# A change to a kernel

A Trainium2 kernel in Tile. Each change is traced through the code before it is run; then its result is given, and at the end why.

## The inputs

From the reference program:

~~~python
kernel_name = 'mk_conv_preact_d4_conv_nhwc128_8b66a7'
~~~

The reference program's inputs, by name, type and shape:

~~~text
x: float32 [4, 128, 128, 128]
L0_conv_w_off: float32 [72, 128]
L0_conv_b_off: float32 [72]
L0_conv_w_def: float32 [128, 128, 3, 3]
L1_conv_W: float32 [9, 128, 128]
L2_conv_Wself: float32 [128, 128]
L2_conv_Wm: float32 [128, 128]
L2_conv_Wk: float32 [128, 128]
L3_conv_norm_g: float32 [128]
L3_conv_norm_b: float32 [128]
L3_conv_left_w: float32 [128, 128]
L3_conv_left_b: float32 [128]
L3_conv_right_w: float32 [128, 128]
L3_conv_right_b: float32 [128]
L3_conv_lgate_w: float32 [128, 128]
L3_conv_lgate_b: float32 [128]
L3_conv_rgate_w: float32 [128, 128]
L3_conv_rgate_b: float32 [128]
L3_conv_ogate_w: float32 [128, 128]
L3_conv_ogate_b: float32 [128]
L3_conv_onorm_g: float32 [128]
L3_conv_onorm_b: float32 [128]
L3_conv_to_out_w: float32 [128, 128]
L3_conv_to_out_b: float32 [128]
~~~

## The kernel

This version passes the check below. Parts that the changes do not touch are left out, as marked.

~~~python
from contextlib import ExitStack
from functools import partial
from itertools import chain
import concourse.bass as bass
import concourse.tile as tile
from concourse import mybir
from concourse.masks import make_identity
from concourse._compat import with_exitstack
F32 = mybir.dt.float32
I32 = mybir.dt.int32
BF16 = mybir.dt.bfloat16
AF = mybir.ActivationFunctionType
ALU = mybir.AluOpType
AX = mybir.AxisListType
PSUM = bass.MemoryType.PSUM
DRAM = bass.MemoryType.DRAM
P = 128
B = 4
S = 128
NG = 4
NK = 9
NL = NK * NG
CG = P // NG
GS = 4
NGN = P // GS
PADW = S + 2
GN_EPS = 1e-5
LN_EPS = 1e-5
TAPS = 9
NQ = 4
DQ = P // NQ
# ... lines 32 to 38 stand in the diff
NSPLIT = 3
NPART = 2 * NSPLIT
OW = S + 4
OH = S + 6
NROW = OH * OW
class Consts:
    pass
def make_consts(nc, pool):
    c = Consts()
    c.ident = pool.tile([P, P], F32, name="ident")
    make_identity(nc, c.ident)
    c.ones = pool.tile([P, P], F32, name="ones")
    nc.vector.memset(c.ones, 1.0)
# ... lines 52 to 58 left out
    nc.gpsimd.affine_select(
        out=gview, in_=gview, pattern=[[-GS, NGN], [0, GS]], compare_op=ALU.is_ge,
        fill=0.0, base=0, channel_multiplier=1,
    )
    nc.gpsimd.affine_select(
        out=gview, in_=gview, pattern=[[GS, NGN], [0, GS]], compare_op=ALU.is_ge,
# ... lines 65 to 69 left out
def scale_shift(nc, c, pool, mean, var, tag):
# ... lines 71 to 75 left out
    nc.vector.tensor_scalar(t, mean, s, -1.0, ALU.mult, ALU.mult)
    return std, s, t
def gn_free(nc, c, work, keep, psum, stats, tag):
    n = stats.shape[2]
# ... lines 80 to 88 left out
    nc.vector.tensor_tensor(d, d, d, ALU.mult)
# ... lines 90 to 102 left out
def gn_part(nc, c, work, keep, psum, stats, tag, bank, shift=None):
    mv = work.tile([P, 2], F32, name="gp_mv")
    nc.vector.bn_aggr(mv, stats.rearrange("p n s -> p (n s)"))
    if shift is not None:
# ... lines 107 to 113 left out
    nc.vector.tensor_tensor(d, d, d, ALU.mult)
# ... lines 115 to 120 left out
def gn_steps(nc, c, work, keep, psum, stats, tag, got):
    n = stats.shape[2]
    mv = work.tile([P, NGN, 2], F32, name="gf_mv")
    for g in range(NGN):
        nc.vector.bn_aggr(mv[:, g, :], stats[:, g, :, :].rearrange("p n s -> p (n s)", n=n))
        if g % 8 == 7:
            yield
# ... lines 128 to 130 left out
    yield
    nc.tensor.matmul(mean_bc, lhsT=c.mean, rhs=mcol, start=True, stop=True)
    yield
    d = work.tile([P, NGN], F32, name="gf_d")
    nc.vector.tensor_tensor(d, mcol, mean_bc, ALU.subtract)
    nc.vector.tensor_tensor(d, d, d, ALU.mult)
# ... lines 137 to 140 left out
    yield
# ... lines 142 to 147 left out
    yield
    mvp = work.tile([P, 2], F32, name="gf_mvp")
    nc.vector.tensor_copy(mvp, col)
    yield
    got.extend(scale_shift(nc, c, keep, mvp[:, 0:1], mvp[:, 1:2], tag))
    yield
def deform_layer(tc, c, small, x, w_off, b_off, w_def, x1, tabs, offs):
    nc = tc.nc
    RC = 16
    RP = 8
    RO = 4
    NROWS = 1 + NG * NPART
    NB = RY * PADW
# ... lines 161 to 195 stand in the diff
                    for after, factors in ((-1, (-1, 1, 0)), (0, (1, -2, 1)), (1, (0, 1, 0))):
# ... lines 197 to 208 stand in the diff
                            elif f:
# ... lines 210 to 222 stand in the diff
                nc.vector.memset(t, 0.0)
                for q in range(4):
                    nc.vector.memset(t[32 * q : 32 * q + 1], 1.0)
                return t
            parts_of = [moving(f"parts_of_{i}", 6, RY) for i in range(3)]
            last = moving("parts_of_last", 2, 1)
            zrow = prep.tile([NXB, 2 * SX * P], F32, name="zrow")
            nc.vector.memset(zrow, 0.0)
            zoff = prep.tile([NL * NSPLIT, 2, 4 * OW], BF16, name="zoff")
            nc.vector.memset(zoff, 0.0)
            for b in range(B):
                t = tabs[b].rearrange("x (r s) c -> x r s c", s=SX)
                nc.scalar.dma_start(
                    t[0:NXB, 0:2].rearrange("x r s c -> x (r s c)"), zrow
                )
                nc.scalar.dma_start(
                    t[0:NXB, S + 2 : S + 3].rearrange("x r s c -> x (r s c)"), zrow[:, 0 : SX * P]
                )
                for r0 in range(0, S, NXB - 1):
                    for xb, s0, n in ((0, 0, 2), (NXB - 1, 2, RX)):
                        nc.scalar.dma_start(
                            t[xb : xb + 1, 2 + r0 : 1 + r0 + NXB, s0 : s0 + n].rearrange(
                                "x r s c -> (x r) (s c)"
                            ),
                            zrow[0 : NXB - 1, 0 : n * P],
                        )
                o = offs[b].rearrange("(p h) c -> p h c", p=NL * NSPLIT)
                for h in range(2):
                    o2 = o[:, 2 * h : 2 * h + 2]
                    nc.scalar.dma_start(o2[:, :, 0 : 2 * OW], zoff[:, :, 0 : 2 * OW])
                    nc.scalar.dma_start(o2[:, :, (S + 2) * OW :], zoff)
        keep = ctx.enter_context(tc.tile_pool(name="l0keep", bufs=2))
# ... lines 255 to 263 stand in the diff
        def count_of(b, stats):
            for r in range(S // RC):
                for h in range(2):
                    xc = one.tile([P, RC, S // 2], F32, name="xhalf")
                    nc.sync.dma_start(
                        xc, x[b, :, r * RC : (r + 1) * RC, h * S // 2 : (h + 1) * S // 2]
                    )
                    for _ in range(4):
                        yield
                    for g in range(NGN // 2):
                        nc.vector.bn_stats(
                            stats[:, h * NGN // 2 + g, r, :], xc[:, :, g * GS : (g + 1) * GS]
                        )
# ... lines 277 to 284 stand in the diff
        def scales_of(b, stats):
            got = []
            yield from gn_steps(nc, c, one, keep, ps_g, stats, "x", got)
            _, s, t = got
            across = ps_g.tile([2 * NL, 2, P], F32, name="st_ps", tag="gn_ps")
            for i, v in enumerate((s, t)):
                diag = one.tile([P, P], F32, name=f"diag_{i}")
                nc.vector.tensor_scalar(diag, c.ident, v, None, ALU.mult)
                nc.tensor.matmul(
                    across[:, i], lhsT=c.ones[:, 0 : 2 * NL], rhs=diag, start=True, stop=True
                )
            yield
            st = keep.tile([2 * NL, 2, P], F32, name="st")
            nc.vector.tensor_copy(st, across)
            koff = keep.tile([2 * NL, S], F32, name="koff")
            nc.vector.tensor_scalar(koff, st[:, 1], wsum, boff, ALU.mult, ALU.add)
            scales[b] = (s, t, st, koff)
            yield
        loaded = {}
        def load_group(n):
            if n not in loaded and n < B * S // RO:
                b, y = n * RO // S, n * RO % S
                loaded[n] = three.tile([P, RO, S], F32, name="xin")
                nc.sync.dma_start(loaded[n], x[b, :, y : y + RO, :])
        def prepared(b, y0):
            s, t, st, koff = scales[b]
            table = tabs[b].rearrange("x (r s) c -> x r s c", s=SX)
            for h in range(0, RP, RO):
                n = (b * S + y0 + h) // RO
# ... lines 314 to 316 left out
                xc = loaded.pop(n)
                if h == 0:
                    rows = one.tile([P, 2 * RO, P], F32, name="rows")
                pt = ps_g.tile([P, RO, P], F32, name="img_ps", tag="gn_ps")
                for i in range(RO):
                    nc.tensor.transpose(pt[:, i], xc[:, i, :], c.ident)
                yield
                nc.scalar.activation(rows[:, h : h + RO], pt, AF.Identity, bias=t, scale=s)
                if h + RO == RP:
                    for q in range(RX):
                        src = rows[q:S:RX]
                        for x0, at in ((0, q + 2), (1, q - 2)):
                            if at >= 0:
                                nc.sync.dma_start(
                                    table[x0 : x0 + NXB - 1, 2 + y0 : 2 + y0 + RP, at, :], src
                                )
                yield
                po = ps_g.tile([2 * NL, RO, S], F32, name="off_ps", tag="gn_ps")
                nc.tensor.matmul(po, lhsT=woff, rhs=xc, start=True, stop=True)
                yield
                off = one.tile([2 * NL, RO, S], F32, name="off")
                nc.vector.tensor_tensor(
                    off, po, st[:, 0].unsqueeze(1).to_broadcast([2 * NL, RO, S]), ALU.mult
# ... lines 340 to 343 left out
                yield
                flat = off.rearrange("p r c -> p (r c)")
                rest = one.tile([2 * NL, RO, S], F32, name="rest")
                left = off
                for i in range(NSPLIT):
                    part = parts[:, i, h : h + RO, 2 : S + 2]
                    nc.scalar.copy(part, left)
# ... lines 351 to 354 left out
                    if i + 1 < NSPLIT:
                        nc.gpsimd.tensor_tensor(rest, left, part, ALU.subtract)
                        left = rest
                    nc.vector.scalar_tensor_tensor(
                        parts[:, NSPLIT + i, h : h + RO, 2 : S + 2], off, 0.0, part,
                        ALU.is_gt, ALU.mult,
                    )
                    yield
            at = (y0 + 2) * OW
            nc.sync.dma_start(
                offs[b].rearrange("(l n) c -> l n c", n=NPART)[:, :, at : at + RP * OW],
                parts.rearrange("l n r c -> l n (r c)"),
            )
            ready[b] = y0 + RP
        def load_parts(t, b, j, rows, taps):
            for d in range(2):
                for kx in range(3):
                    p0 = 64 * (1 - d) + 32 * (kx // 2) + 1
                    k0 = kx % 2 * len(taps)
                    first = ((d * 3 + taps[0]) * 3 + kx) * NG * NPART
                    nc.sync.dma_start(
                        t[p0 : p0 + NROWS - 1, k0 : k0 + len(taps)].rearrange(
                            "p k r c -> p k (r c)"
                        ),
                        bass.AP(
                            offs[b].tensor,
                            offs[b].offset
                            + first * NROW + (RY * j + 2 - taps[0]) * OW + 2 - kx,
                            [[NROW, NROWS - 1], [3 * NG * NPART * NROW - OW, len(taps)],
                             [1, rows * OW]],
                        ),
                    )
        def load_offsets(b, j):
            t = parts_of[(b * NYB + j) % 3]
            load_parts(t, b, j, RY, (0, 1, 2))
            if j + 1 == NYB:
# ... lines 391 to 454 stand in the diff
            y = y0
            while y < y1:
                r = y % RC
                if r == 0:
                    chunk[b] = two.tile([P, RC, S], F32, name="x1c")
                n = min(RC - r, y1 - y)
                nc.vector.scalar_tensor_tensor(
                    chunk[b][:, r : r + n, :], pc[:, y - y0 : y - y0 + n, :], 0.0,
                    xr[:, y - y0 : y - y0 + n, :], ALU.max, ALU.add,
                )
                y += n
                if y % RC == 0:
                    to_count.extend(
                        (stats[:, g, y // RC - 1, :], chunk[b][:, :, g * GS : (g + 1) * GS])
                        for g in range(NGN)
                    )
                    nc.sync.dma_start(x1[b, :, y - RC : y, :], chunk[b])
# ... lines 472 to 500 stand in the diff
        beside = {"now": None, "norms": [], "rows": 0, "count": iter(())}
        def x1_norm(b, stats):
            got = []
            yield from gn_steps(nc, c, one, small, ps_g, stats, f"x1_{b}", got)
            norms[b] = got[1:]
        def counting(b):
            stats = one.tile([P, NGN, S // RC, 6], F32, name="stats0")
            yield from count_of(b, stats)
            beside["norms"].append(scales_of(b, stats))
        def step():
            if beside["now"] is None:
                b, y0 = divmod(beside["rows"], S)
                if beside["norms"]:
                    beside["now"] = beside["norms"].pop(0)
                elif b < B and b in scales:
                    beside["now"] = prepared(b, y0)
                    beside["rows"] += RP
                else:
                    return False
            try:
                next(beside["now"])
            except StopIteration:
                beside["now"] = None
            return True
        def need(b, row):
            while ready[b] <= min(row, S - 1):
# ... lines 527 to 546 stand in the diff
                b, j = blocks[n]
                need(b, RY * j + 2)
                rows_in[n] = load_offsets(b, j)
        order = {getattr(mybir.EngineType, e) for e in ("PE", "Activation", "DVE", "Pool", "SP")}
        ctx.enter_context(tc.manual_schedule(engines=order))
        stats = one.tile([P, NGN, S // RC, 6], F32, name="stats0")
        for n in range(3):
            load_group(n)
        count_at_once(0, stats)
        for _ in scales_of(0, stats):
            pass
        load_row(0)
        load_row(1)
# ... lines 560 to 593 stand in the diff
                if not (j == 0 and i == 0):
                    next(beside["count"], None)
                elif b + 1 < B:
                    beside["count"] = counting(b + 1)
            for _ in convs:
                pass
            if j == 0:
                if b:
                    count(len(to_count))
# ... lines 603 to 624 stand in the diff
        beside["norms"].append(x1_norm(B - 1, stats))
        while step():
            pass
        ends = wp.tile([2 * NL, 2], F32, name="ends")
        nc.vector.tensor_reduce(ends[:, 0:1], ranges[:, 0], AX.X, ALU.max)
        nc.vector.tensor_reduce(ends[:, 1:2], ranges[:, 1], AX.X, ALU.min)
        most = wp.tile([2 * NL, 1], F32, name="most")
        nc.vector.scalar_tensor_tensor(most, ends[:, 1:2], -1.0, ends[:, 0:1], ALU.mult, ALU.max)
        most_ps = ps_g.tile([1, 2 * NL], F32, name="most_ps", tag="gn_ps")
        nc.tensor.matmul(
            most_ps, lhsT=most, rhs=c.ident[0 : 2 * NL, 0 : 2 * NL], start=True, stop=True
        )
        row = wp.tile([1, 1], F32, name="most_row")
# ... lines 638 to 642 left out
def deform_general(tc, c, norms, x, w_off, b_off, w_def, x1, imgs):
    nc = tc.nc
    RC = 16
    RB = 4
    YB = 8
    with ExitStack() as ctx:
        wp = ctx.enter_context(tc.tile_pool(name="l0w", bufs=1))
        keep = ctx.enter_context(tc.tile_pool(name="l0keep", bufs=2))
        one = ctx.enter_context(tc.tile_pool(name="l0one", bufs=1))
        two = ctx.enter_context(tc.tile_pool(name="l0two", bufs=2))
        three = ctx.enter_context(tc.tile_pool(name="l0three", bufs=3))
        ps_g = ctx.enter_context(tc.tile_pool(name="l0ps_g", bufs=1, space=PSUM))
        ps_i = ctx.enter_context(tc.tile_pool(name="l0ps_i", bufs=1, space=PSUM))
        ps_o = ctx.enter_context(tc.tile_pool(name="l0ps_o", bufs=1, space=PSUM))
        ps_t = ctx.enter_context(tc.tile_pool(name="l0ps_t", bufs=3, space=PSUM))
        ps_c = ctx.enter_context(tc.tile_pool(name="l0ps_c", bufs=2, space=PSUM))
        woff = wp.tile([P, 2 * NL], F32, name="woff")
        nc.scalar.dma_start(woff, w_off)
        wdef = wp.tile([P, NK, P], F32, name="wdef")
        nc.scalar.dma_start(wdef, w_def)
        base = wp.tile([P, 2, 3, 3, NG], F32, name="base")
        basei = wp.tile([P, 2, 3, 3, NG], I32, name="basei")
        nc.gpsimd.iota(
            basei[:, 0], pattern=[[1, 3], [0, 3], [0, NG]], base=0, channel_multiplier=0
        )
        nc.gpsimd.iota(
            basei[:, 1], pattern=[[0, 3], [1, 3], [0, NG]], base=0, channel_multiplier=1
# ... lines 670 to 672 left out
        boff = wp.tile([P, 2 * NL], F32, name="boff")
        nc.scalar.dma_start(boff, b_off.partition_broadcast(P))
        nc.vector.tensor_tensor(base, base, boff, ALU.add)
        rowi = wp.tile([P, S], I32, name="rowi")
        nc.gpsimd.iota(rowi, pattern=[[1, S]], base=0, channel_multiplier=0)
        row = wp.tile([P, S], F32, name="row")
        nc.vector.tensor_copy(row, rowi)
        groupi = wp.tile([P, NK, NG], I32, name="groupi")
        nc.gpsimd.iota(
            groupi, pattern=[[0, NK], [PADW, NG]], base=0, channel_multiplier=0
        )
        group = wp.tile([P, NK, NG], F32, name="group")
# ... lines 685 to 688 left out
        wsum = wp.tile([P, 2 * NL], F32, name="wsum")
        nc.vector.tensor_copy(wsum, wsum_ps)
        rim = wp.tile([104, 5, 3 * 2 * CG], F32, name="rim")
        nc.vector.memset(rim, 0.0)
        for img in imgs:
            edge = img.rearrange("(p r x) e -> p r (x e)", p=104, r=5)
            nc.scalar.dma_start(edge[:, :, 0 : 2 * CG], rim[:, :, 0 : 2 * CG])
            nc.scalar.dma_start(edge[:, :, (PADW * 2 - 3) * 2 * CG :], rim)
        def norm_and_table(b):
            stats = one.tile([P, NGN, S // RC, 6], F32, name="stats0")
            for r in range(S // RC):
                xc = two.tile([P, RC, S], F32, name="xstat")
                nc.sync.dma_start(xc, x[b, :, r * RC : (r + 1) * RC, :])
                for g in range(NGN):
                    nc.vector.bn_stats(stats[:, g, r, :], xc[:, :, g * GS : (g + 1) * GS])
                yield
            _, s, t = gn_free(nc, c, one, keep, ps_g, stats, "x")
            koff = keep.tile([P, 2 * NL], F32, name="koff")
            nc.vector.scalar_tensor_tensor(koff, wsum, t, base, ALU.mult, ALU.add)
            got[b] = (s, koff)
            yield
            table = imgs[b].rearrange("(y x) (k e) -> x y k e", x=PADW, k=2)
            def block():
                return three.tile([P, YB, NG, 2, CG], F32, name="pair")
            def put(tile_, y, n):
                src = tile_[:, 0:n].rearrange("p y g k e -> p (y g) (k e)")
                rows = slice(y * NG, (y + n) * NG)
                nc.sync.dma_start(table[1 : S + 1, rows, 0, :], src)
                nc.scalar.dma_start(table[0:S, rows, 1, :], src)
            now = block()
            nc.vector.memset(now[:, 0, :, 0, :], 0.0)
            for y0 in range(0, S, YB):
                xr = two.tile([P, YB, S], F32, name="xrows")
                nc.sync.dma_start(xr, x[b, :, y0 : y0 + YB, :])
                after = block()
                if y0 + YB == S:
                    nc.vector.memset(after[:, 0, :, 1, :], 0.0)
                    nc.vector.memset(after[:, 1], 0.0)
                for h in range(0, YB, 4):
                    pt = ps_i.tile([P, 4, NG, CG], F32, name="img_ps")
                    for i in range(4):
                        nc.tensor.transpose(
                            pt[:, i].rearrange("p g e -> p (g e)"), xr[:, h + i, :], c.ident
                        )
                    nc.scalar.activation(
                        now[:, h : h + 4, :, 1, :], pt, AF.Identity, bias=t, scale=s
                    )
                    n = min(4, YB - h - 1)
                    nc.scalar.activation(
                        now[:, h + 1 : h + 1 + n, :, 0, :], pt[:, 0:n], AF.Identity, bias=t, scale=s
# ... lines 739 to 743 left out
                put(now, y0, YB)
                now = after
                yield
            put(now, S, 2)
            yield
        def samples(b, y0, s, koff, xr):
            po = ps_o.tile([P, RB, 2 * NL], F32, name="off_ps", tag="off_ps")
            for i in range(RB):
                nc.tensor.matmul(po[:, i, :], lhsT=xr[:, i, :], rhs=woff, start=True, stop=True)
            p = two.tile([P, RB, 2, NL], F32, name="pos")
            pf = p.rearrange("p h d l -> p h (d l)")
            nc.vector.scalar_tensor_tensor(
                pf, po, s, koff.unsqueeze(1).to_broadcast([P, RB, 2 * NL]), ALU.mult, ALU.add
            )
            nc.vector.tensor_tensor(
                p[:, :, 0, :], p[:, :, 0, :],
                row[:, y0 : y0 + RB].unsqueeze(2).to_broadcast([P, RB, NL]), ALU.add,
            )
            nc.vector.tensor_scalar(pf, pf, 0.0, float(S + 1), ALU.max, ALU.min)
            fi = two.tile([P, RB, 2, NL], I32, name="floori")
            nc.vector.tensor_copy(fi, p)
            f = two.tile([P, RB, 2, NL], F32, name="floorf")
            nc.vector.tensor_copy(f, fi)
            over = two.tile([P, RB, 2, NL], F32, name="over")
            nc.vector.tensor_tensor(over, f, p, ALU.is_gt)
            nc.vector.tensor_tensor(f, f, over, ALU.subtract)
            fr = two.tile([P, 2, RB, 2, NL], F32, name="frac")
            nc.vector.tensor_tensor(fr[:, 1], p, f, ALU.subtract)
            nc.vector.tensor_scalar(fr[:, 0], fr[:, 1], -1.0, 1.0, ALU.mult, ALU.add)
            at = two.tile([P, RB, NL], F32, name="at")
            nc.vector.scalar_tensor_tensor(
                at, f[:, :, 0, :], float(NG * PADW), f[:, :, 1, :], ALU.mult, ALU.add
            )
            idx = two.tile([P, RB, NL], I32, name="idx")
            nc.vector.tensor_tensor(
                idx, at, group.unsqueeze(1).to_broadcast([P, RB, NL]), ALU.add
            )
            wt = two.tile([P, RB, NL, 2, 2], F32, name="wt")
            for i in range(2):
                for j in range(2):
                    nc.vector.tensor_tensor(
                        wt[:, :, :, i, j], fr[:, i, :, 1, :], fr[:, j, :, 0, :], ALU.mult
# ... lines 786 to 788 left out
        for _ in norm_and_table(0):
            pass
        for b in range(B):
            ahead = norm_and_table(b + 1) if b + 1 < B else iter(())
            s, koff = got[b]
            stats = one.tile([P, NGN, S // RC, 6], F32, name="stats1")
            for y0 in range(0, S, RB):
                xr = three.tile([P, RB, S], F32, name="xres")
                nc.sync.dma_start(xr, x[b, :, y0 : y0 + RB, :])
                idx, wt = samples(b, y0, s, koff, xr)
                if y0 % RC == 0:
                    x1c = two.tile([P, RC, S], F32, name="x1c")
                pc = ps_c.tile([P, RB, S], F32, name="conv_ps")
                for i in range(RB):
                    gt = three.tile([P, NL, 4 * CG], F32, name="gather")
# ... lines 804 to 808 left out
                    corners = gt.rearrange("p l (k e) -> p (l k) e", e=CG)
                    weights = wt[:, i].rearrange("p l a b -> p (l a b)")
                    nc.vector.tensor_tensor(
                        corners, corners, weights.unsqueeze(2).to_broadcast([P, NL * 4, CG]), ALU.mult
                    )
                    nc.vector.tensor_tensor(
                        gt[:, :, 0 : 2 * CG], gt[:, :, 0 : 2 * CG], gt[:, :, 2 * CG : 4 * CG], ALU.add
                    )
                    val = two.tile([P, NK, NG * CG], F32, name="val")
                    nc.vector.tensor_tensor(
                        val.rearrange("p k (g e) -> p (k g) e", g=NG),
                        gt[:, :, 0:CG], gt[:, :, CG : 2 * CG], ALU.add,
                    )
                    valT = three.tile([P, NK, S], F32, name="valT")
                    for k in range(0, NK, 3):
                        pt = ps_t.tile([P, 3, S], F32, name="val_ps")
                        for j in range(3):
                            nc.tensor.transpose(pt[:, j, :], val[:, k + j, :], c.ident)
                        nc.scalar.copy(valT[:, k : k + 3, :], pt)
                    for k in range(NK):
                        nc.tensor.matmul(
                            pc[:, i, :], lhsT=wdef[:, k, :], rhs=valT[:, k, :],
                            start=(k == 0), stop=(k == NK - 1),
                        )
                r0 = y0 % RC
                nc.vector.scalar_tensor_tensor(
                    x1c[:, r0 : r0 + RB, :].rearrange("p h w -> p (h w)"),
                    pc.rearrange("p h w -> p (h w)"), 0.0,
                    xr.rearrange("p h w -> p (h w)"), ALU.max, ALU.add,
                )
                if r0 + RB == RC:
                    for g in range(NGN):
                        nc.vector.bn_stats(
                            stats[:, g, y0 // RC, :], x1c[:, :, g * GS : (g + 1) * GS]
                        )
                    nc.sync.dma_start(x1[b, :, y0 + RB - RC : y0 + RB, :], x1c)
                next(ahead, None)
            for _ in ahead:
                pass
            for to, v in zip(norms[b], gn_free(nc, c, one, keep, ps_g, stats, "x1")[1:]):
                nc.vector.tensor_copy(to, v)
def scan_layer(tc, c, small, x1, w, norms, x2T):
    nc = tc.nc
    RB = 4
    PAD = TAPS // 2
    WP = S + 2 * PAD
    HB = B // 2
    stats = small.tile([P, B, S // RB, 6], F32, name="stats2")
# ... lines 857 to 859 left out
    with ExitStack() as ctx:
        wp = ctx.enter_context(tc.tile_pool(name="l1w", bufs=1))
        two = ctx.enter_context(tc.tile_pool(name="l1two", bufs=2))
        three = ctx.enter_context(tc.tile_pool(name="l1three", bufs=3))
        ps_x = ctx.enter_context(tc.tile_pool(name="l1ps_x", bufs=4, space=PSUM))
        ps_c = ctx.enter_context(tc.tile_pool(name="l1ps_c", bufs=4, space=PSUM))
        wt = wp.tile([P, TAPS, P], F32, name="wconv")
        nc.scalar.dma_start(wt, w.rearrange("k i o -> i k o"))
        carry = [
            [wp.tile([P, HB, WP], F32, name=f"carry_{i}_{h}") for h in range(2)] for i in range(2)
        ]
        for pair in carry:
            for t in pair:
                nc.vector.memset(t, 0.0)
        def rows(y0):
            xc = three.tile([P, B, RB, S], F32, name="x1rows")
            for b in range(B):
                nc.sync.dma_start(
                    xc[:, b], x1[b, y0 : y0 + RB, :, :].rearrange("h w c -> w h c")
                )
            return xc
        def turned(xc, i):
# ... lines 882 to 891 left out
        for y in range(S):
# ... lines 893 to 900 left out
            if y:
                for h in range(2):
                    pc = ps_c.tile([P, HB, S], F32, name="conv1_ps")
                    for k in range(TAPS):
                        nc.tensor.matmul(
                            pc, lhsT=wt[:, k, :], rhs=old[h][:, :, k : k + S],
# ... lines 907 to 921 left out
            if i == RB - 1:
                y0 = y + 1 - RB
# ... lines 924 to 934 left out
def message_and_triangle(tc, c, x2T, counted, w2, w3, out, x3T, gateT, stdT):
# ... lines 936 to 941 left out
    with ExitStack() as ctx:
        wp = ctx.enter_context(tc.tile_pool(name="l3w", bufs=1))
# ... lines 944 to 962 left out
        with tc.tile_pool(name="l3prep", bufs=1) as prep, tc.tile_pool(
            name="l3ps_w", bufs=2, space=PSUM
        ) as ps_w:
            raw = prep.tile([P, NP_], F32, name="wraw")
            braw = prep.tile([1, NP_], F32, name="braw")
            blocks = raw[:, 0 : NQ * 4 * DQ].rearrange("p (q n e) -> p q n e", q=NQ, n=4)
# ... lines 969 to 1000 left out
        one = ctx.enter_context(tc.tile_pool(name="l3one", bufs=1))
        two = ctx.enter_context(tc.tile_pool(name="l3two", bufs=2))
        ps_p = ctx.enter_context(tc.tile_pool(name="l3ps_p", bufs=2, space=PSUM))
        ps_s = ctx.enter_context(tc.tile_pool(name="l3ps_s", bufs=4, space=PSUM))
        def pair():
            return ps_p.tile([P, 2, 512], F32, name="pair_ps")
        def single(shape=(P, 512)):
            return ps_s.tile(list(shape), F32, name="one_ps", tag="one_ps")
        xs = {}
        def taken_in(b):
            X = xs[b] = big.tile([P, S, S], F32, name="X")
            _, _, s2, t2 = gn_part(nc, c, two, two, ps_s, stats2[:, b], "x2", "one_ps")
# ... lines 1013 to 1054 left out
            _, _, s3, t3 = gn_part(
# ... lines 1056 to 1063 left out
            pc = single((P, 1))
# ... lines 1065 to 1194 left out
        for _ in taken_in(0):
# ... lines 1196 to 1205 left out
def tile_preact_convs(ctx: ExitStack, tc: tile.TileContext, x, w_off, b_off, w_def, w_conv,
# ... lines 1207 to 1211 left out
    dram = ctx.enter_context(tc.tile_pool(name="dram", bufs=1, space=DRAM))
# ... lines 1213 to 1220 left out
    x1 = dram.tile([B, S, S, S], F32, name="x1")
# ... lines 1222 to 1268 left out
~~~

## The check

Each version is built for the chip and then run in the instruction-level simulator with its race detector on. The run must end, and the outputs must be finite and agree with the reference within bounds. A version can fail by a data race, a semaphore race, a deadlock, NaN or inf, wrong values, a read of memory that it has not written, or a refusal by the build. The simulator fills memory that was never written with NaN and refuses most reads of bytes that still belong to an earlier tile. Tile gives a tile its slot at its first write; tiles of one tag take their slots in the order in which the code first writes them, while other ready work may be reordered; a deadlock over slots is found when the kernel is built.

## Change 1, to the kernel above

~~~diff
--- before.py
+++ after.py
@@ -32,7 +32,8 @@
 RY, RX = 3, 4
 SY, SX = RY + 2, RX + 2
 NS = SY * SX
-LANES = NS * NG
+LANES = 2 * NS
+HALF = P // 2
 NXB = S // RX + 1
 NG_X = S // RX // 4
 NYB = S // RY + 1
@@ -161,35 +162,37 @@
     with ExitStack() as ctx:
         wp = ctx.enter_context(tc.tile_pool(name="l0w", bufs=1))
         ps_g = ctx.enter_context(tc.tile_pool(name="l0ps_g", bufs=1, space=PSUM))
-        ps_t = ctx.enter_context(tc.tile_pool(name="l0ps_t", bufs=2, space=PSUM))
-        ps_v = ctx.enter_context(tc.tile_pool(name="l0ps_v", bufs=2, space=PSUM))
+        ps_t = ctx.enter_context(tc.tile_pool(name="l0ps_t", bufs=3, space=PSUM))
+        ps_v = ctx.enter_context(tc.tile_pool(name="l0ps_v", bufs=3, space=PSUM))
         ps_c = ctx.enter_context(tc.tile_pool(name="l0ps_c", bufs=1, space=PSUM))
         woff = wp.tile([P, 2 * NL], F32, name="woff")
         nc.scalar.dma_start(woff, w_off)
         boff = wp.tile([2 * NL, 1], F32, name="boff")
         nc.scalar.dma_start(boff, b_off.rearrange("o n -> n o"))
-        wdef = wp.tile([P, NK, P], F32, name="wdef")
-        nc.scalar.dma_start(wdef, w_def)
+        wdef = wp.tile([P, 2, NK, P], F32, name="wdef")
+        nc.scalar.dma_start(wdef[:, 0], w_def)
+        for h in range(0, P, HALF):
+            nc.scalar.dma_start(wdef[HALF - h : P - h, 1], w_def[h : h + HALF])
         wsum_ps = ps_g.tile([2 * NL, 1], F32, name="wsum_ps", tag="gn_ps")
         nc.tensor.matmul(wsum_ps, lhsT=woff, rhs=c.ones[:, 0:1], start=True, stop=True)
         wsum = wp.tile([2 * NL, 1], F32, name="wsum")
         nc.vector.tensor_copy(wsum, wsum_ps)
         ranges = wp.tile([2 * NL, 2, B * S // RO], F32, name="ranges")
-        spread = wp.tile([P, RX, P], BF16, name="spread")
+        spread = wp.tile([P, 2, RX, P], BF16, name="spread")
         nc.vector.memset(spread, 0.0)
         with tc.tile_pool(name="l0prep", bufs=1) as prep:
-            mask = prep.tile([NG, LANES], F32, name="mask")
+            mask = prep.tile([NG, NG * NS], F32, name="mask")
             nc.vector.memset(mask, 1.0)
             nc.gpsimd.affine_select(
-                out=mask, in_=mask, pattern=[[1, LANES]], compare_op=ALU.is_ge,
+                out=mask, in_=mask, pattern=[[1, NG * NS]], compare_op=ALU.is_ge,
                 fill=0.0, base=0, channel_multiplier=-NS,
             )
             nc.gpsimd.affine_select(
-                out=mask, in_=mask, pattern=[[-1, LANES]], compare_op=ALU.is_ge,
+                out=mask, in_=mask, pattern=[[-1, NG * NS]], compare_op=ALU.is_ge,
                 fill=0.0, base=NS - 1, channel_multiplier=NS,
             )
             mask = mask.rearrange("p (g y x) -> p g y x", y=SY, x=SX)
-            picks = prep.tile([NG, 2, 3, RX, LANES], BF16, name="picks")
+            picks = prep.tile([NG, 2, 3, RX, P], BF16, name="picks")
             nc.vector.memset(picks, 0.0)
             for d in range(2):
                 for place in range(RX):
@@ -197,12 +200,13 @@
                         at = place + 1 + after
                         if at >= (SX, SY)[d]:
                             continue
-                        for i, f in enumerate(factors):
-                            to = picks[:, d, i, place].rearrange(
+                        for i, f, h in ((i, f, h) for i, f in enumerate(factors) for h in range(2)):
+                            to = picks[:, d, i, place, HALF * h : HALF * h + LANES].rearrange(
                                 "p (g y x) -> p g y x", y=SY, x=SX
                             )
                             to, of = (
-                                (v[:, :, :, at] if d == 0 else v[:, :, at]) for v in (to, mask)
+                                (v[:, :, :, at] if d == 0 else v[:, :, at])
+                                for v in (to, mask[:, 2 * h : 2 * h + 2])
                             )
                             if i == 2 and f:
                                 nc.vector.memset(to, 1.0)
@@ -210,13 +214,11 @@
                                 nc.vector.tensor_scalar(to, of, float(f), None, ALU.mult)
             for q in range(4):
                 p0 = 32 * q
-                nc.scalar.dma_start(
-                    spread[p0 : p0 + 1, :, 0:LANES], picks[0:1, q // 2, 2]
-                )
+                nc.scalar.dma_start(spread[p0 : p0 + 1, q % 2], picks[0:1, q // 2, 2])
                 for n in range(NPART):
                     p1 = p0 + 1 + n
                     nc.scalar.dma_start(
-                        spread[p1 : p0 + NROWS : NPART, :, 0:LANES], picks[:, q // 2, n // NSPLIT]
+                        spread[p1 : p0 + NROWS : NPART, q % 2], picks[:, q // 2, n // NSPLIT]
                     )
             def moving(name, taps, rows):
                 t = wp.tile([P, taps, rows, OW], BF16, name=name)
@@ -255,9 +257,13 @@
         one = ctx.enter_context(tc.tile_pool(name="l0one", bufs=1))
         two = ctx.enter_context(tc.tile_pool(name="l0two", bufs=2))
         three = ctx.enter_context(tc.tile_pool(name="l0three", bufs=3))
-        pixels = [wp.tile([P, NXB, P], F32, name=f"pixels_{i}") for i in range(2)]
+        pixels = [wp.tile([P, NXB, HALF], F32, name=f"pixels_{i}") for i in range(3)]
         for t in pixels:
             nc.vector.memset(t, 0.0)
+        ring = wp.tile([P, 3 * RY, NK, PADW], F32, name="ring")
+        def ring_rows(n, r0, r1):
+            at = (n * RY + r0) % (3 * RY)
+            return ring[:, at : at + r1 - r0]
         parts = wp.tile([2 * NL, NPART, RP, OW], BF16, name="parts")
         nc.vector.memset(parts, 0.0)
         scales = {}
@@ -277,8 +283,10 @@
                         if g % 8 == 7:
                             yield
         def count_at_once(b, stats):
+            spare = ring.rearrange("p r k c -> p (r k c)")
             for r in range(S // RC):
-                xc = three.tile([P, RC, S], F32, name="xc", tag="v")
+                xc = spare[:, r % 5 * RC * S : (r % 5 + 1) * RC * S]
+                xc = xc.rearrange("p (r c) -> p r c", c=S)
                 nc.sync.dma_start(xc, x[b, :, r * RC : (r + 1) * RC, :])
                 for g in range(NGN):
                     nc.vector.bn_stats(stats[:, g, r, :], xc[:, :, g * GS : (g + 1) * GS])
@@ -391,64 +399,80 @@
                 load_parts(last, b, NYB, 1, (2,))
             return t
         def load_pixels(b, j):
-            t = pixels[(b * NYB + j) % 2]
+            t = pixels[(b * NYB + j) % 3]
             for g in range(NG):
+                p0, c0 = g // 2 * HALF + g % 2 * NS, g % 2 * CG
                 nc.sync.dma_start(
-                    t[g * NS : (g + 1) * NS, :, g * CG : (g + 1) * CG],
+                    t[p0 : p0 + NS, :, c0 : c0 + CG],
                     tabs[b][0:NXB, RY * SX * j : RY * SX * j + NS, g * CG : (g + 1) * CG].rearrange(
                         "x l c -> l x c"
                     ),
                 )
             return t
         def spread_offsets(src, kx, slot, rows, first):
-            tp = ps_t.tile([P, 2, 512], F32, name="t_ps")
+            in_columns = ps_t.tile([P, 512], F32, name="t_ps", tag="t_ps")
+            in_rows = ps_t.tile([P, 512], F32, name="t_ps", tag="t_ps")
             n = rows * PADW
+            k = 32 + NROWS
             for i in range(RX):
-                p0 = 32 * (kx // 2)
+                for h in range(0, P, HALF):
+                    nc.tensor.matmul(
+                        in_columns[h : h + HALF, 0:n].rearrange("p (r c) -> p r c", c=PADW)[
+                            :, :, i:PADW:RX
+                        ],
+                        lhsT=spread[0:k, kx // 2, i, h : h + HALF],
+                        rhs=src[0:k, slot, :, i:PADW:RX], start=True, stop=True,
+                    )
+                for h in range(0, P if i < rows else 0, HALF):
+                    nc.tensor.matmul(
+                        in_rows[h : h + HALF, i * PADW : (i + 1) * PADW],
+                        lhsT=spread[HALF : HALF + k, kx // 2, first + i, h : h + HALF],
+                        rhs=src[HALF : HALF + k, slot, i, 0:PADW], start=True, stop=True,
+                    )
+            return in_columns, in_rows, n
+        def tents(in_columns, in_rows, n):
+            tent = three.tile([P, NB], F32, name="tent")
+            nc.scalar.copy(tent[:, 0:n], in_columns[:, 0:n])
+            return in_rows, tent, n
+        def product(m, in_rows, tent, n):
+            pair = (t[:, 0:n].rearrange("p (r c) -> p r c", c=PADW) for t in (in_rows, tent))
+            nc.vector.tensor_tensor(m, *pair, ALU.mult)
+        def sample(to, m, pix, xb):
+            side = int(xb >= NXB // 2)
+            w = to.shape[2]
+            for d in range(2):
+                p0, p1 = HALF * d, HALF * (d ^ side)
                 nc.tensor.matmul(
-                    tp[:, 0, 0:n].rearrange("p (r c) -> p r c", c=PADW)[:, :, i:PADW:RX],
-                    lhsT=spread[p0 : p0 + NROWS, i, :],
-                    rhs=src[p0 : p0 + NROWS, slot, :, i:PADW:RX], start=True, stop=True,
-                )
-                if i < rows:
-                    p0 += 64
-                    nc.tensor.matmul(
-                        tp[:, 1, i * PADW : (i + 1) * PADW],
-                        lhsT=spread[p0 : p0 + NROWS, first + i, :],
-                        rhs=src[p0 : p0 + NROWS, slot, i, 0:PADW], start=True, stop=True,
-                    )
-            return tp, n
-        def tents(tp, n):
-            tent = three.tile([LANES, NB], F32, name="tent")
-            nc.scalar.copy(tent[:, 0:n], tp[0:LANES, 0, 0:n])
-            return tp, tent, n
-        def product(m, tp, tent, n):
-            nc.vector.tensor_tensor(m, tp[0:LANES, 1, 0:n], tent[:, 0:n], ALU.mult)
-        def sample(m, pix, i, rows):
-            n = rows * RX
-            vp = ps_v.tile([P, 4 * n + 2 * rows], F32, name="v_ps")
-            for h in range(4 if i + 1 < NG_X else 5):
-                xb = 4 * i + h
-                w = RX if h < 4 else 2
-                nc.tensor.matmul(
-                    vp[:, h * n : h * n + rows * w].rearrange("p (k c) -> p k c", c=w),
-                    lhsT=pix[0:LANES, xb, :], rhs=m[:, :, RX * xb : RX * xb + w],
-                    start=True, stop=True,
-                )
-            return vp
-        def keep_samples(vp, v, i, rows):
-            n = rows * RX
-            c0 = 4 * RX * i
-            to = v[:, :, c0 : c0 + 4 * RX].rearrange("p k (h c) -> p k h c", c=RX)
-            of = vp[:, 0 : 4 * n].rearrange("p (h k c) -> p k h c", h=4, c=RX)
-            if i % 2:
-                nc.scalar.copy(to, of)
+                    to[p1 : p1 + HALF], lhsT=pix[p0 : p0 + LANES, xb, :],
+                    rhs=m[p0 : p0 + LANES, :, RX * xb : RX * xb + w], start=True, stop=True,
+                )
+        def bank_of(rows, w):
+            vp = ps_v.tile([P, 512], F32, name="v_ps")
+            return vp[:, 0 : rows * w].rearrange("p (k c) -> p k c", c=w), vp[:, rows * w :]
+        def unit_of(m, pix, v, i):
+            xb = i % 2 * (NXB // 2) + i // 2 * 4
+            body, rest = bank_of(NK * RY, 4 * RX)
+            blocks = [(body[:, :, RX * h : RX * h + RX], m, pix, xb + h) for h in range(4)]
+            rest = rest[:, 0 : 2 * NK * RY].rearrange("p (k c) -> p k c", c=2)
+            if i + 1 == NG_X:
+                blocks.append((rest, m, pix, xb + 4))
+            return blocks, (body, rest, v, RX * xb, i)
+        def keep_samples(body, rest, v, c0, i):
+            to = v[:, :, c0 : c0 + 4 * RX]
+            if i % 4:
+                nc.scalar.copy(to, body)
             else:
-                nc.vector.tensor_copy(to, of)
+                nc.vector.tensor_copy(to, body)
             if i + 1 == NG_X:
-                nc.vector.tensor_copy(
-                    v[:, :, c0 + 4 * RX :], vp[:, 4 * n :].rearrange("p (k c) -> p k c", c=2)
-                )
+                nc.vector.tensor_copy(v[:, :, S:], rest)
+        def sample_row(m, pix, v):
+            for side in range(2):
+                xb = [side * (NXB // 2) + h for h in range(NXB // 2 + side)]
+                c0, c1 = RX * xb[0], min(RX * xb[-1] + RX, PADW)
+                body, _ = bank_of(3, c1 - c0)
+                for i in xb:
+                    sample(body[:, :, RX * i - c0 : min(RX * i + RX, c1) - c0], m, pix, i)
+                nc.vector.tensor_copy(v[:, :, c0:c1], body)
         chunk = {}
         to_count = []
         def finish(b, y0, y1, pc, xr, stats):
@@ -472,29 +496,36 @@
         def count(n):
             for _ in range(min(n, len(to_count))):
                 nc.vector.bn_stats(*to_count.pop(0))
-        def convolved(b, y0, y1, terms, stats, first, each):
+        def convolved(b, y0, y1, terms, stats, every):
             n = y1 - y0
-            xr = one.tile([P, RY, S], F32, name="xres")
+            xr = two.tile([P, RY, S], F32, name="xres")
             nc.sync.dma_start(xr[:, 0:n], x[b, :, y0:y1, :])
             pc = ps_c.tile([P, RY, S], F32, name="conv_ps")
             todo = [(term, kx) for term in terms for kx in range(3)]
-            for m, ((ky, at, v, k0, r0, r1), kx) in enumerate(todo):
-                if m >= first and (m - first) % each == 0:
-                    yield
-                nc.tensor.matmul(
-                    pc[:, at : at + r1 - r0, :], lhsT=wdef[:, 3 * ky + kx, :],
-                    rhs=v[:, k0 + kx, r0:r1, kx : kx + S],
-                    start=m == 0, stop=m + 1 == len(todo),
-                )
+            for m, ((ky, at, v), kx) in enumerate(todo):
+                if m % (len(todo) // 3) == 0:
+                    for _ in range(every):
+                        yield
+                k, rows = 3 * ky + kx, v.shape[1]
+                for side, x0, x1 in ((0, 0, HALF - kx), (1, HALF - kx, S)):
+                    nc.tensor.matmul(
+                        pc[:, at : at + rows, x0:x1], lhsT=wdef[:, side, k, :],
+                        rhs=v[:, :, k if v.shape[2] == NK else kx, x0 + kx : x1 + kx],
+                        start=m == 0 and side == 0, stop=m + 1 == len(todo) and side == 1,
+                    )
             yield
             finish(b, y0, y1, pc, xr, stats)
-        def terms_of(j, before, now):
+        def terms_of(n, j):
             if j == 0:
-                return 0, 1, [(2, 0, now, 6, 2, 3), (1, 0, now, 3, 1, 2), (0, 0, now, 0, 0, 1)]
-            return RY * j - 2, RY * j + 1, [
-                (0, 0, before, 0, 1, 3), (1, 0, before, 3, 2, 3),
-                (0, 2, now, 0, 0, 1), (2, 0, now, 6, 0, 3), (1, 1, now, 3, 0, 2),
-            ]
+                return 0, 1, [(ky, 0, ring_rows(n, ky, ky + 1)) for ky in (2, 1, 0)]
+            terms = []
+            for ky in (2, 1, 0):
+                at = 0
+                for r0, r1 in ((ky - 2, 0), (0, ky + 1)) if n % 3 == 0 else ((ky - 2, ky + 1),):
+                    if r0 < r1:
+                        terms.append((ky, at, ring_rows(n, r0, r1)))
+                        at += r1 - r0
+            return RY * j - 2, RY * j + 1, terms
         blocks = [(b, j) for b in range(B) for j in range(NYB)]
         norms = [None] * B
         ready = [0] * B
@@ -527,20 +558,28 @@
                 if not step():
                     next(beside["count"], None)
         assert NK == NG_X + 1
+        stream = []
+        for n, (b, j) in enumerate(blocks):
+            stream.extend(("m", n, k) for k in range(NK))
+            if j + 1 == NYB:
+                stream.extend(("me", n, k) for k in range(3))
         rows_in, spreads, tentss, ms = {}, {}, {}, {}
         made = [0, 0, 0]
         def advance(stage, upto):
-            while made[stage] < min(upto, NK * len(blocks)):
-                n, k = divmod(made[stage], NK)
+            while made[stage] < min(upto, len(stream)):
+                name, n, k = item = stream[made[stage]]
                 ky, kx = divmod(k, 3)
-                if stage == 0:
-                    spreads[n, k] = spread_offsets(rows_in[n], kx, kx % 2 * 3 + ky, RY, 0)
+                if stage == 0 and name == "m":
+                    spreads[item] = spread_offsets(rows_in[n], kx, kx % 2 * 3 + ky, RY, 0)
+                elif stage == 0:
+                    spreads[item] = spread_offsets(last, k, k % 2, 1, RY)
                 elif stage == 1:
-                    tentss[n, k] = tents(*spreads.pop((n, k)))
+                    tentss[item] = tents(*spreads.pop(item))
                 else:
                     if k == 0:
-                        ms[n] = two.tile([LANES, NK, RY, PADW], F32, name="m")
-                    product(ms[n][:, k].rearrange("p r c -> p (r c)"), *tentss.pop((n, k)))
+                        pool, rows, taps = (two, RY, NK) if name == "m" else (one, 1, 3)
+                        ms[name, n] = pool.tile([P, rows, taps, PADW], F32, name=name)
+                    product(ms[name, n][:, :, k], *tentss.pop(item))
                 made[stage] += 1
         def load_row(n):
             if n < len(blocks):
@@ -560,34 +599,45 @@
         pixel_tiles = {0: load_pixels(*blocks[0])}
         for k in range(NK + 2):
             advance(2, k - 1)
+            advance(1, k)
             advance(0, k + 1)
-            advance(1, k)
-        vps, before, convs, stats = None, None, iter(()), None
+        convs, stats = iter(()), None
+        half, full = None, None
         for n, (b, j) in enumerate(blocks):
             load_row(n + 2)
             if n + 1 < len(blocks):
                 pixel_tiles[n + 1] = load_pixels(*blocks[n + 1])
             pix = pixel_tiles.pop(n)
-            m = ms.pop(n).rearrange("p k r c -> p (k r) c")
+            m = ms.pop(("m", n)).rearrange("p r k c -> p (r k) c")
             end = j + 1 == NYB
-            if end:
-                me = one.tile([LANES, 3, PADW], F32, name="me")
-            v = three.tile([P, NK, RY, PADW], F32, name="v")
-            vk = v.rearrange("p k r c -> p (k r) c")
+            v = ring_rows(n, 0, RY).rearrange("p r k c -> p (r k) c")
             for i in range(NG_X):
-                if vps is not None:
-                    keep_samples(*vps)
+                if i:
+                    advance(2, made[2] + 1)
+                    advance(1, made[2] + 1)
                 next(convs, None)
-                advance(2, made[2] + 1)
+                if i == NG_X // 2:
+                    advance(0, made[2] + 2)
+                    advance(2, made[2] + 1)
+                    advance(1, made[2] + 1)
+                these, kept = unit_of(m, pix, v, i)
+                before = half[0] if half is not None else []
+                for h in range(2):
+                    for to in (before[2 + h :: 2], these[h : h + 1]):
+                        for block in to:
+                            sample(*block)
+                if i == 0:
+                    advance(2, made[2] + 1)
+                    advance(1, made[2] + 1)
+                if full is not None:
+                    keep_samples(*full)
+                advance(0, made[2] + 2)
                 if end and i < 3:
-                    product(me[:, i, :], *tents(*spread_offsets(last, i, i % 2, 1, RY)))
-                vps = sample(m, pix, i, NK * RY), vk, i, NK * RY
-                advance(1, made[2] + 1)
-                advance(0, made[2] + 2)
-                if i == NG_X // 2:
                     advance(2, made[2] + 1)
                     advance(1, made[2] + 1)
                     advance(0, made[2] + 2)
+                full = half[1] if half is not None else None
+                half = these, kept
                 count(6)
                 for _ in range(2 if ready[b] < min(S, RY * j + 26) else 1):
                     step()
@@ -603,22 +653,23 @@
                     beside["norms"].append(x1_norm(b - 1, stats))
                 stats = one.tile([P, NGN, S // RC, 6], F32, name="stats1")
             if not end:
-                convs = convolved(b, *terms_of(j, before, v), stats, 6 if j else 9, 2)
+                convs = convolved(b, *terms_of(n, j), stats, 2)
             else:
-                keep_samples(*vps)
-                vps = None
-                ve = one.tile([P, 3, 1, PADW], F32, name="ve")
-                vek = ve.rearrange("p k r c -> p (k r) c")
-                for i in range(NG_X):
-                    keep_samples(sample(me, pix, i, 3), vek, i, 3)
+                keep_samples(*full)
+                for block in half[0][2:]:
+                    sample(*block)
+                keep_samples(*half[1])
+                half, full = None, None
+                ve = one.tile([P, 1, 3, PADW], F32, name="ve")
+                sample_row(ms.pop(("me", n))[:, 0], pix, ve[:, 0])
                 convs = chain(
-                    convolved(b, *terms_of(j, before, v), stats, 6, 3),
+                    convolved(b, *terms_of(n, j), stats, 1),
                     convolved(
                         b, S - 1, S,
-                        [(2, 0, ve, 0, 0, 1), (1, 0, v, 3, 2, 3), (0, 0, v, 0, 1, 2)], stats, 3, 6,
+                        [(2, 0, ve), (1, 0, ring_rows(n, 2, 3)), (0, 0, ring_rows(n, 1, 2))],
+                        stats, 1,
                     ),
                 )
-            before = v
         for _ in convs:
             pass
         count(len(to_count))
~~~

### Trace

1. Hunks in order.
 - Constants: `LANES` becomes 2*30 = 60, `HALF` = 64.
 - Setup: `ps_t` and `ps_v` get 3 slots; `wdef` gains a half-swapped copy; `spread` gains an axis; `mask` stays 120 wide and `picks` becomes 128 wide.
 - Setup writes: factors go per half, and the `spread` DMAs go to `q % 2`.
 - Buffers: three 64-column `pixels`; a persistent 9-row `ring` replaces pool tag `v`.
 - `count_at_once` stages its loads in `ring`.
 - `load_pixels`, `spread_offsets`, `tents`, `product`, `sample`, `keep_samples` are rewritten; `sample_row` is new.
 - `convolved` and `terms_of` read the ring with two weight sides; `xres` moves to `two`.
 - `stream` adds "me" items; the main loop is re-pipelined with `half`/`full`.

2. Space. PSUM: `ps_g` 1 + `t_ps` 3 + `v_ps` 3 + `conv_ps` 1 = 8 banks, one per tile (512 fp32 at most). SBUF per partition: ring 9*9*130*4 = 42120, exactly the three `v` tiles removed (3*14040). `wdef` +4608, `spread` +1024, `pixels` 33792 to 25344 (-8448), `xres` +1536: net about -1280. Growth is negative.

3. Spread contraction. `spread[0:k, kx // 2, ...]` has k = 57, so it covers two quadrants of offsets. Does the neighbour quadrant leak in? Quadrant q is written only at `q % 2`, over a memset of 0.0, so rows 25..56 of side 0 and 0..31 of side 1 are zero weights. The moving rows were memset (0.0, and 1.0 at 32q), hence finite even for `last` slot 1 in the second quadrant. Zero times finite adds nothing. Columns 60..63 and 124..127 of `picks` are zero, so `m` is 0 there.

4. `t_ps` slots: three, two per spread. Prologue: spread 0 takes slots 0, 1; tents 0 frees 0; spread 1 takes 2, 0; product 0 frees 1 and tents 1 frees 2; spread 2 takes 1, 2. The need is that spread s follows tents s-1 and product s-2. The prologue ends (k=10) with made = [11, 10, 9]. In the loop `advance(2)`, `advance(1, made[2] + 1)`, `advance(0, made[2] + 2)` keep that order; at i=4 the extra `advance(0)` comes before the second product. At i=0 and in the end block the triple has the same order. No slot waits on a later instruction.

5. Counts: 8 products per block plus one at i=4 gives 9; an end block adds 3, matching its three "me" items. So after block n all of m n+1 exists, and "me" n exists before `sample_row`. Spreads two ahead reach n+2, k=1, and `load_row(n + 2)` comes at the block's start. `last` is filled with the row load for its end block, two blocks before.

6. Two slots for `m`: does the first write of m n+2 wait for the slot of m n while leftover samples of it are still to come? Leftovers `before[2 + h :: 2]` of block n run at i=0 of block n+1; the first product of m n+2 is the `if i == 0: advance(2...)` placed after them. This order closes it. `pixels` has three copies, so loading n+1 overwrites n-2, not the n-1 still sampled at i=0.

7. `v_ps`: unit t is sampled at t and t+1 and copied at t+2. At t the units t-2, t-1, t are live; t-3 was copied at t-1. Three slots suffice. At the end block `full`, the leftovers and `half` are flushed before `sample_row`, which takes one bank per side (192 and 198 columns). Unit: 27*16 = 432 plus 54 for `rest` = 486 of 512.

8. Row tiles in one bank. `sample` writes a bank from rows 0..59 and from rows 64..123. The Trainium skill's PSUM page quotes AWS that different row tiles must not access one bank at once, yet measures the collision per bank × 32-partition quadrant. With `p1 = HALF * (d ^ side)`, the first row tile goes to one half of the partitions and the second to the other. Does a bank mix sides? Units have xb = i%2*16 + i//2*4: i=6 gives 12..15 (side 0), i=7 gives 28..31 plus 32 (side 1). Never mixed; `sample_row` separates sides too. So no quadrant has two row tiles. `in_columns` and `in_rows`, whose quadrants do overlap, are separate banks. The quoted sentence read strictly still leaves a risk.

9. Channel layout. Group g sits at row g//2*64 + g%2*30, column g%2*32; half d thus gives channels 64d..64d+63. Side 1 lands swapped. `wdef[HALF - h : P - h, 1] = w_def[h : h + HALF]` swaps the weights alike. Columns below 64 are side 0 (xb < 16); the convolution splits at x+kx = 64 with `HALF - kx`. All x in 0..127 are covered once.

10. Accumulation. Only m=0, side 0 has `start`, which clears bits over the bank; side 1 then meets clear bits and overwrites. The first term is ky=2, in a three-row sum rows 0..2 (for n%3==0 the pair (0,0) is skipped), so every pc row in use is written before additions. Legal.

11. Ring rows. Output a with tap ky needs row ky-2+a relative to block n, as the old terms had. n%3==1: ky=0 starts at (3-2) = 1; n%3==0: rows 7..8 then 0. j=0 uses row ky; the last row uses `ve`, row 2, row 1. All agree with the removed lists.

12. Read before copy? Unit 7 of block n-1 is copied at i=1 of block n. With `every` = 2, todo 9 or 15 gives yields at m = 0, 3, 6 or 0, 5, 10, twice each, so the first matmul runs at i=2. Closed by one iteration. `every` = 1 occurs only after the flush. Eight `next` calls reach `finish`; a chain's last finish is drained by `for _ in convs`. Block n's first copy into the slot of n-3 comes at i=2, after the convolution of n-2 ended in block n-1.

13. `count_at_once`: 5*2048 = 10240 of 10530 elements; the tile is one, so overlapping accesses are tracked. `product` has one PSUM input and one SBUF input starting at partition 0. Matmul starts are 0 or 64 on both operands and output.

14. No fault follows. The riskiest access is two row tiles writing one `v_ps` bank, closed by `p1 = HALF * (d ^ side)` keeping quadrants disjoint; next is the ring read at i=2, closed by the double yield. The version is expected to pass.

Verdict before the run: it passes the check (chance of passing: 80 in 100).

### Result

The version passed the check.

## Why change 1 passed

A near version failed with a data race:

~~~text
PsumBankConflict: PSUM bank conflict (core 0): PE WRITE(v_ps_1033) and the earlier PE WRITE(v_ps_1033) both use PSUM bank 5, partitions 64-95, and nothing orders them: the earlier instruction is PE instruction #336 and engine PE is only synchronized with PE instructions through #333. PSUM collision: two Tensor Engine matmuls from different row tiles (stationary operands at SBUF partitions 64 and 0, tiling mode 64x64) write the same PSUM bank quadrant (partitions 64-127 and 64-127) without ordering. The PE array runs different row tiles of one tiling mode concurrently; on trn2 this is NRT error 1004 (PSUM_COLLISION) at 4 or more fp32 columns per matmul and silently wrong sums at 1-2 columns.
[cut]
~~~

From that version to this one (the hunks that bear on the fault; 5 others are left out):

~~~diff
--- before.py
+++ after.py
@@ -425,48 +426,52 @@
                 for h in range(0, P if i < rows else 0, HALF):
                     nc.tensor.matmul(
-                        tp[h : h + HALF, 1, i * PADW : (i + 1) * PADW],
+                        in_rows[h : h + HALF, i * PADW : (i + 1) * PADW],
                         lhsT=spread[HALF : HALF + k, kx // 2, first + i, h : h + HALF],
                         rhs=src[HALF : HALF + k, slot, i, 0:PADW], start=True, stop=True,
                     )
-            return tp, n
-        def tents(tp, n):
+            return in_columns, in_rows, n
+        def tents(in_columns, in_rows, n):
             tent = three.tile([P, NB], F32, name="tent")
-            nc.scalar.copy(tent[:, 0:n], tp[:, 0, 0:n])
-            return tp, tent, n
-        def product(m, tp, tent, n):
-            in_rows, in_columns = (
-                t.rearrange("p (r c) -> p r c", c=PADW) for t in (tp[:, 1, 0:n], tent[:, 0:n])
-            )
-            nc.vector.tensor_tensor(m, in_rows, in_columns, ALU.mult)
-        def sample(m, pix, i, rows):
-            vp = ps_v.tile([P, 18 * rows], F32, name="v_ps")
-            body = vp[:, 0 : 16 * rows].rearrange("p (k s h c) -> p k s h c", s=2, h=2, c=RX)
-            todo = [
-                (16 * side + 2 * i + h, side, body[:, :, side, h])
-                for h in range(2) for side in range(2)
-            ]
+            nc.scalar.copy(tent[:, 0:n], in_columns[:, 0:n])
+            return in_rows, tent, n
+        def product(m, in_rows, tent, n):
+            pair = (t[:, 0:n].rearrange("p (r c) -> p r c", c=PADW) for t in (in_rows, tent))
+            nc.vector.tensor_tensor(m, *pair, ALU.mult)
+        def sample(to, m, pix, xb):
+            side = int(xb >= NXB // 2)
+            w = to.shape[2]
+            for d in range(2):
+                p0, p1 = HALF * d, HALF * (d ^ side)
+                nc.tensor.matmul(
+                    to[p1 : p1 + HALF], lhsT=pix[p0 : p0 + LANES, xb, :],
+                    rhs=m[p0 : p0 + LANES, :, RX * xb : RX * xb + w], start=True, stop=True,
+                )
+        def bank_of(rows, w):
+            vp = ps_v.tile([P, 512], F32, name="v_ps")
+            return vp[:, 0 : rows * w].rearrange("p (k c) -> p k c", c=w), vp[:, rows * w :]
+        def unit_of(m, pix, v, i):
+            xb = i % 2 * (NXB // 2) + i // 2 * 4
+            body, rest = bank_of(NK * RY, 4 * RX)
+            blocks = [(body[:, :, RX * h : RX * h + RX], m, pix, xb + h) for h in range(4)]
+            rest = rest[:, 0 : 2 * NK * RY].rearrange("p (k c) -> p k c", c=2)
             if i + 1 == NG_X:
-                rest = vp[:, 16 * rows :].rearrange("p (k c) -> p k c", c=2)
-                todo.append((NXB - 1, 1, rest))
-            for xb, side, to in todo:
-                w = to.shape[2]
-                for d in range(2):
-                    p0, p1 = HALF * d, HALF * (d ^ side)
-                    nc.tensor.matmul(
-                        to[p1 : p1 + HALF], lhsT=pix[p0 : p0 + LANES, xb, :],
-                        rhs=m[p0 : p0 + LANES, :, RX * xb : RX * xb + w], start=True, stop=True,
-                    )
-            return vp
-        def keep_samples(vp, v, i, rows):
-            to = v[:, :, 0:S].rearrange("p k (s i e) -> p k s i e", s=2, e=2 * RX)[:, :, :, i]
-            of = vp[:, 0 : 16 * rows].rearrange("p (k s e) -> p k s e", s=2, e=2 * RX)
+                blocks.append((rest, m, pix, xb + 4))
+            return blocks, (body, rest, v, RX * xb, i)
+        def keep_samples(body, rest, v, c0, i):
+            to = v[:, :, c0 : c0 + 4 * RX]
             if i % 4:
-                nc.scalar.copy(to, of)
+                nc.scalar.copy(to, body)
             else:
-                nc.vector.tensor_copy(to, of)
+                nc.vector.tensor_copy(to, body)
             if i + 1 == NG_X:
-                nc.vector.tensor_copy(
-                    v[:, :, S:], vp[:, 16 * rows :].rearrange("p (k c) -> p k c", c=2)
-                )
+                nc.vector.tensor_copy(v[:, :, S:], rest)
+        def sample_row(m, pix, v):
+            for side in range(2):
+                xb = [side * (NXB // 2) + h for h in range(NXB // 2 + side)]
+                c0, c1 = RX * xb[0], min(RX * xb[-1] + RX, PADW)
+                body, _ = bank_of(3, c1 - c0)
+                for i in xb:
+                    sample(body[:, :, RX * i - c0 : min(RX * i + RX, c1) - c0], m, pix, i)
+                nc.vector.tensor_copy(v[:, :, c0:c1], body)
         chunk = {}
         to_count = []
@@ -595,23 +609,34 @@
                 pixel_tiles[n + 1] = load_pixels(*blocks[n + 1])
             pix = pixel_tiles.pop(n)
-            m = ms.pop(n).rearrange("p r k c -> p (r k) c")
+            m = ms.pop(("m", n)).rearrange("p r k c -> p (r k) c")
             end = j + 1 == NYB
-            if end:
-                me = one.tile([P, 1, 3, PADW], F32, name="me")
-            vk = ring_rows(n, 0, RY).rearrange("p r k c -> p (r k) c")
+            v = ring_rows(n, 0, RY).rearrange("p r k c -> p (r k) c")
             for i in range(NG_X):
-                if vps is not None:
-                    keep_samples(*vps)
+                if i:
+                    advance(2, made[2] + 1)
+                    advance(1, made[2] + 1)
                 next(convs, None)
-                advance(2, made[2] + 1)
+                if i == NG_X // 2:
+                    advance(0, made[2] + 2)
+                    advance(2, made[2] + 1)
+                    advance(1, made[2] + 1)
+                these, kept = unit_of(m, pix, v, i)
+                before = half[0] if half is not None else []
+                for h in range(2):
+                    for to in (before[2 + h :: 2], these[h : h + 1]):
+                        for block in to:
+                            sample(*block)
+                if i == 0:
+                    advance(2, made[2] + 1)
+                    advance(1, made[2] + 1)
+                if full is not None:
+                    keep_samples(*full)
+                advance(0, made[2] + 2)
                 if end and i < 3:
-                    product(me[:, :, i], *tents(*spread_offsets(last, i, i % 2, 1, RY)))
-                vps = sample(m, pix, i, NK * RY), vk, i, NK * RY
-                advance(1, made[2] + 1)
-                advance(0, made[2] + 2)
-                if i == NG_X // 2:
                     advance(2, made[2] + 1)
                     advance(1, made[2] + 1)
                     advance(0, made[2] + 2)
+                full = half[1] if half is not None else None
+                half = these, kept
                 count(6)
                 for _ in range(2 if ready[b] < min(S, RY * j + 26) else 1):
@@ -631,10 +656,11 @@
                 convs = convolved(b, *terms_of(n, j), stats, 2)
             else:
-                keep_samples(*vps)
-                vps = None
+                keep_samples(*full)
+                for block in half[0][2:]:
+                    sample(*block)
+                keep_samples(*half[1])
+                half, full = None, None
                 ve = one.tile([P, 1, 3, PADW], F32, name="ve")
-                vek = ve.rearrange("p r k c -> p (r k) c")
-                for i in range(NG_X):
-                    keep_samples(sample(me[:, 0], pix, i, 3), vek, i, 3)
+                sample_row(ms.pop(("me", n))[:, 0], pix, ve[:, 0])
                 convs = chain(
                     convolved(b, *terms_of(n, j), stats, 1),
~~~

The easiest place to break is `sample`: two row tiles, stationary rows 0 and 64, write one `v_ps` bank at partitions `p1 = HALF * (d ^ side)`. Within one side the row tiles land in different halves of the partitions. If a bank mixed sides, row tile 64 of side 0 (d=1) and row tile 0 of side 1 (d=0) would both write partitions 64-127.

The near version did that: its `todo` alternated `for side in range(2)` into one `vp`. The message names stationary partitions 64 and 0, both on 64-127 of one bank, with nothing ordering them; the pair is likely that d=1, d=0 neighbour pair.

Here `xb = i % 2 * (NXB // 2) + i // 2 * 4` gives a unit one side only: i=6 takes 12 to 15, i=7 takes 28 to 31 plus 32. `sample_row` takes a fresh `bank_of` per side. The main loop interleaves the previous unit's blocks with this unit's, but each goes to its own bank. When a slot passes to a unit of the other side, Tile's slot release waits for the `keep_samples` copy, which follows the earlier matmuls.

The deciding rule is in the message: row tiles of one tiling mode may not write one bank quadrant unordered. The Trainium skill's PSUM page measures the same error. It also quotes AWS on the bank without naming quadrants, which is stricter.

The trace in hindsight. The forecast was right. Step 8 decided it: it asked whether a bank mixes sides, worked i=6 and i=7, and found row tiles in disjoint halves. The sums in steps 2, 5, 7, 12 and 13 recount correctly. Step 8 did not spell out that a `v_ps` slot passes between sides on reuse; step 7's copy before each reuse covers it. For the checker, the pass settles step 8's open doubt about the AWS sentence, since disjoint quadrants of one bank were accepted; it settles nothing about the chip. No deciding step rested on left-out lines.

To carry over. When a change packs small matmuls from different row tiles into one PSUM bank, list for each bank every pair of stationary start partition and output partitions, and check that no 32-partition quadrant is written by two row tiles of one tiling mode without an ordering between them.
